# A change to a kernel

A Trainium2 kernel in Tile. Each change is traced through the code before it is run; then its result is given, and at the end why.

## The inputs

From the reference program:

~~~python
kernel_name = 'mk_recurrent_d1_jaxref_r8_1856e0'
~~~

The reference program's inputs, by name, type and shape:

~~~text
L0_attn_x: float32 [2, 1024, 512]
L0_attn_w_qkv: float32 [1536, 512]
L0_attn_b_qkv: float32 [1536]
L0_attn_w_out: float32 [512, 512]
L0_attn_b_out: float32 [512]
L0_ffn_w_gate: float32 [8, 170, 64]
L0_ffn_w_up: float32 [8, 170, 64]
L0_ffn_w_down: float32 [8, 64, 170]
~~~

## The kernel

This version passes the check below. Parts that the changes do not touch are left out, as marked.

~~~python
from contextlib import ExitStack
import numpy as np
import concourse.bass as bass
import concourse.tile as tile
from concourse import mybir
from concourse.masks import make_identity
from concourse._compat import with_exitstack
F32 = mybir.dt.float32
F32R = mybir.dt.float32r
BF16 = mybir.dt.bfloat16
AF = mybir.ActivationFunctionType
ALU = mybir.AluOpType
AX = mybir.AxisListType
PSUM = bass.MemoryType.PSUM
DRAM = bass.MemoryType.DRAM
P = 128
B, S, D = 2, 1024, 512
NT = B * S
H, HD = 32, 16
NG = H // 4
KD = D // P
C8, H8 = D // 8, 170
HID = 8 * H8
NM = (HID + P - 1) // P
EPS = 1e-5
BIG = 1e30
ROW_M, ROW_A = 16, 17
NR = 128
_TRIPLES = [(1, 2, 3), (1, 4, 5), (1, 7, 6), (2, 4, 6), (2, 5, 7), (3, 4, 7), (3, 6, 5)]
# ... lines 30 to 45 left out
TERMS = octonion_terms()
@with_exitstack
def kernel_body(
# ... lines 49 to 57 left out
    wg: bass.AP,
    wu: bass.AP,
    wd: bass.AP,
    cmask: bass.AP,
# ... lines 62 to 65 left out
):
    nc = tc.nc
    NP = NG // 2
    VC = HD + 1
    TT = NT // P
    const = ctx.enter_context(tc.tile_pool(name="const", bufs=1))
    dram = ctx.enter_context(tc.tile_pool(name="dram", bufs=1, space=DRAM))
    spill = ctx.enter_context(tc.tile_pool(name="spill", bufs=2, space=DRAM))
    aw = ctx.enter_context(tc.tile_pool(name="aw", bufs=1))
    wqp = ctx.enter_context(tc.tile_pool(name="wqp", bufs=1))
    stg = ctx.enter_context(tc.tile_pool(name="stg", bufs=2))
    vp = ctx.enter_context(tc.tile_pool(name="vp", bufs=2))
    pp = ctx.enter_context(tc.tile_pool(name="pp", bufs=3))
    op = ctx.enter_context(tc.tile_pool(name="op", bufs=2))
    wk = ctx.enter_context(tc.tile_pool(name="wk", bufs=2))
    ps_e = ctx.enter_context(tc.tile_pool(name="ps_e", bufs=3, space=PSUM))
    ps_x = ctx.enter_context(tc.tile_pool(name="ps_x", bufs=2, space=PSUM))
    ps_o = ctx.enter_context(tc.tile_pool(name="ps_o", bufs=1, space=PSUM))
    ps_m = ctx.enter_context(tc.tile_pool(name="ps_m", bufs=2, space=PSUM))
    ident = const.tile([P, P], F32, name="ident")
    make_identity(nc, ident)
    eps = const.tile([P, 1], F32, name="eps")
    nc.gpsimd.memset(eps, EPS)
    ones = const.tile([64, P], F32, name="ones")
    nc.gpsimd.memset(ones, 1.0)
    xnT = const.tile([P, KD, NT], F32, name="xnT")
    att = dram.tile([TT, P, D], F32, name="att")
    proj = dram.tile([TT, P, D], F32, name="proj")
    al_dram = dram.tile([2, H, S], F32, name="al_dram")
    signs_dram = dram.tile([2, 64, HID], F32, name="signs_dram")
    mw = dram.tile([NM, P, 4, P], F32, name="mw")
    wq_raw, wq_tiles = {}, {}
    def load_wq(gp, eng):
        t = wqp.tile([P, 2, KD, 2, 4, 32], F32, tag="wqr", name=f"wqr_{gp[0]}_{gp[1]}")
        for n in range(2):
            eng.dma_start(
                out=t[:, n].rearrange("p k w h e -> p (k w h e)"), in_=wqk[2 * gp[1] + n]
            )
        wq_raw[gp] = t
    def compact_wq(gp):
        t = wq_raw.pop(gp)
        w = wqp.tile([P, KD, 2, P], F32, tag="wq", name=f"wq_{gp[0]}_{gp[1]}")
        for n in range(2):
            for k in range(KD):
                nc.gpsimd.tensor_copy(
                    w[:, k, :, n * 64 : (n + 1) * 64].rearrange("p w (h d) -> p w h d", d=HD),
                    t[:, n, k, :, :, 0:HD],
                )
        wq_tiles[gp] = w
    q_ring, k_ring = [], []
    def add_ring(pool, qs, ks):
        for n in range(qs):
            q = pool.tile([P, 4, 512], F32R, name=f"q_stack{len(q_ring)}")
            nc.gpsimd.memset(q[64:128].bitcast(F32), 0.0)
            nc.gpsimd.memset(q[64:66].bitcast(F32), 1.0)
            q_ring.append(q)
        for n in range(ks):
            k = pool.tile([P, 4, 512], F32R, name=f"k_stack{len(k_ring)}")
            eng = nc.vector if len(k_ring) < 2 else nc.gpsimd
            eng.memset(k[64:128].bitcast(F32), -1.0)
            k_ring.append(k)
    wv_tiles = {}
    def load_wv(n):
        w = wqp.tile([P, KD, D // 2], F32, tag="wv", name=f"wv_{n}")
        nc.sync.dma_start(
            out=w,
            in_=wv.rearrange("(k p) n -> p k n", p=P)[:, :, n % 2 * 256 : n % 2 * 256 + 256],
        )
        wv_tiles[n] = w
    bqk_sb = aw.tile([P, 2, NP], F32, name="bqk_sb")
    bv_sb = aw.tile([P, D], F32, name="bv_sb")
    mask = aw.tile([P, 512], F32, name="mask")
    bo_sb = aw.tile([P, D], F32, name="bo_sb")
    wo_sb = aw.tile([P, KD, D], F32, name="wo_sb")
    scale = {n: aw.tile([P, 3], F32, name=f"sc_{n}") for n in "gud"}
    early = ctx.enter_context(tc.tile_pool(name="early", bufs=1))
    head = ExitStack()
    tmp = head.enter_context(tc.tile_pool(name="tmp", bufs=2))
    x_tiles = {}
    def load_x(t, eng):
        tag = ("ot", "ot", "oT", "oT", "y", "y", "posb", "scr")[t if t < 8 else t % 6]
        xt = wk.tile([P, D], F32, tag=tag, name=f"xt_{t}", bufs=1 if t in (6, 7) else 2)
        eng.dma_start(out=xt, in_=x[t * P : (t + 1) * P, :])
        x_tiles[t] = xt
    warm = wk.tile([P, 1], F32, tag="sd", name="warm")
    nc.scalar.activation(warm, eps, AF.Sqrt)
    for t in range(8):
        load_x(t, nc.sync)
    load_wq((0, 0), nc.scalar)
    load_wv(0)
    for n in range(2):
        for i in range(4):
            nc.sync.dma_start(
                out=bqk_sb[n * 64 + i * HD : n * 64 + (i + 1) * HD, :, :],
                in_=bqk[i * 32 : i * 32 + HD, :].rearrange(
# ... lines 161 to 163 left out
    al_sb = stg.tile([P, S], F32, tag="st", name="al_sb")[0:H, :]
    nc.gpsimd.dma_start(out=al_sb, in_=calibi)
    nc.gpsimd.dma_start(out=mask, in_=cmask)
    nc.gpsimd.dma_start(out=bv_sb, in_=bv.partition_broadcast(P))
    add_ring(early, 1, 2)
    xn_tiles = {}
    def normal(t):
        xt = x_tiles.pop(t)
        st = wk.tile([P, 6], F32, tag="lst", name=f"lst_{t}")
        nc.vector.bn_stats(st, xt)
        mv = wk.tile([P, 2], F32, tag="mv", name=f"mv_{t}")
        nc.vector.bn_aggr(mv, st)
        sd = wk.tile([P, 1], F32, tag="sd", name=f"sd_{t}")
        nc.scalar.activation(sd, mv[:, 1:2], AF.Sqrt, bias=eps)
        rs = wk.tile([P, 1], F32, tag="rs", name=f"rs_{t}")
        nc.vector.reciprocal(rs, sd)
        nc.vector.tensor_scalar(xt, xt, mv[:, 0:1], rs, ALU.subtract, ALU.mult)
        xn_tiles[t] = xt
    ident16 = aw.tile([P, P], BF16, name="ident16")
    mask16 = aw.tile([P, P], BF16, name="mask16")
    def make_mask():
        make_identity(nc, ident16)
        nc.gpsimd.memset(mask16, 0.0)
        nc.gpsimd.affine_select(
            out=mask16,
            in_=mask16,
            pattern=[[1, P]],
            compare_op=ALU.is_ge,
            fill=-BIG,
            base=0,
            channel_multiplier=-1,
        )
    def pe(ins):
        return tc.keep_in_program_order(ins)
    assert all(j == i ^ k for (i, k), (j, _) in TERMS.items())
    sgn = {n: const.tile([P, 4, 8], F32, name=f"sgn_{n}") for n in "id"}
    def make_signs():
        for n, term in (("i", lambda r, c: TERMS[r, c][1]), ("d", lambda r, c: TERMS[c, r][1])):
            nc.gpsimd.memset(sgn[n], 1.0)
            for row in range(8):
                for col in range(8):
                    if term(row, col) < 0:
                        lo = (row % 2) * 64
                        nc.gpsimd.memset(sgn[n][lo : lo + 64, row // 2, col : col + 1], -1.0)
    w_tiles = {}
    def load_weight(src, name):
        if name == "g":
            w = vp.tile([P, 8, H8], F32, tag="v", name="w_g")
        else:
            w = tmp.tile([P, 8, H8], F32, tag="w", name=f"w_{name}", bufs=1)
        nc.gpsimd.dma_start(out=w[0:64].rearrange("p j o -> p (j o)"), in_=src)
        pairs = src.rearrange("p (j s o) -> p j s o", s=2, o=H8)
        swapped = w[64:128].rearrange("p (j s) o -> p j s o", s=2)
        for n in range(2):
            nc.gpsimd.dma_start(out=swapped[:, :, n, :], in_=pairs[:, :, 1 - n, :])
        w_tiles[name] = w
    def ternary_sum(name):
        w = w_tiles[name][0:64].rearrange("p j o -> p (j o)")
        part = wk.tile([64, 1], F32, tag="wsum", name=f"wsum_{name}")
        nc.vector.tensor_reduce(part, w, AX.X, ALU.add, apply_absolute_value=True)
        w_tiles[name, "sum"] = part
    def ternary_total(name):
        tot = ps_m.tile([P, 512], F32, tag="m", name=f"tot_{name}")
        part = w_tiles.pop((name, "sum"))
        pe(nc.tensor.matmul(tot[:, 0:1], lhsT=ones, rhs=part, start=True, stop=True))
        sc = scale[name]
        n = 1.0 / (64 * HID)
        nc.vector.tensor_scalar_mul(sc[:, 0:1], tot[:, 0:1], n)
        nc.vector.tensor_scalar_mul(sc[:, 1:2], sc[:, 0:1], 0.5)
        nc.vector.tensor_scalar_mul(sc[:, 2:3], sc[:, 0:1], -0.5)
    def ternary_signs(name):
        w = w_tiles[name].rearrange("p j o -> p (j o)")
        sc = scale[name]
        q = tmp.tile([P, HID], F32, tag="m", name=f"q_{name}")
        nc.vector.tensor_scalar(q, w, sc[:, 2:3], None, ALU.is_lt)
        nc.vector.scalar_tensor_tensor(w, w, sc[:, 1:2], q, ALU.is_gt, ALU.subtract)
    def keep_signs(n, name):
        nc.sync.dma_start(
            out=signs_dram[n], in_=w_tiles[name][0:64].rearrange("p j o -> p (j o)")
        )
    nat = {}
    def expand_down(kp, half):
        if half == 0:
            nat[kp] = tmp.tile([P, 8, H8], F32, tag="m", name=f"m_d_{kp}")
        for k in range(4 * half, 4 * half + 4):
            nc.scalar.activation(
                nat[kp][:, k, :],
                w_tiles["d"][:, k ^ kp * 2, :],
                AF.Identity,
                scale=sgn["d"][:, kp, k : k + 1],
            )
    def turn_down(kp, first):
        m = nat[kp].rearrange("p k o -> p (k o)")
        last = min(first + 4, NM)
        pt = ps_m.tile([P, 4, P], F32, tag="m", name=f"ptd_{kp}_{first}")
        for mt in range(first, last):
            fs = min(P, HID - mt * P)
            pe(nc.tensor.transpose(pt[:fs, mt - first, :], m[:, mt * P : mt * P + fs], ident))
        md = wk.tile([P, 4, P], F32R, tag="ot", name=f"md_{kp}_{first}")
        full = min(last, HID // P) - first
        nc.scalar.copy(md[:, 0:full, :], pt[:, 0:full, :])
        nc.gpsimd.dma_start(
            out=mw[first : first + full, :, kp, :].rearrange("m p n -> p m n"),
            in_=md[:, 0:full, :].bitcast(F32),
        )
        if last == NM:
            fs = HID - (NM - 1) * P
            nc.scalar.copy(md[:fs, full, :], pt[:fs, full, :])
            nc.gpsimd.dma_start(out=mw[NM - 1, 0:fs, kp, :], in_=md[:fs, full, :].bitcast(F32))
    def alibi_parts():
        for n in range(2):
            part = tmp.tile([P, 8, H8], F32R, tag="m", name=f"al_{n}")
            part = part.rearrange("p k o -> p (k o)")[0:H, 0:S]
            if n == 0:
                nc.vector.tensor_copy(part, al_sb)
                high = part
            else:
                nc.vector.tensor_tensor(part, al_sb, high.bitcast(F32), ALU.subtract)
            nc.sync.dma_start(out=al_dram[n], in_=part.bitcast(F32))
    def norm_item(t):
        pt = ps_m.tile([P, KD, P], F32, tag="m", name=f"ptx_{t}")
        xn = xn_tiles.pop(t)
        for c in range(KD):
            pe(nc.tensor.transpose(pt[:, c, :], xn[:, c * P : (c + 1) * P], ident))
        nc.scalar.copy(xnT[:, :, t * P : (t + 1) * P], pt)
    def q_of(b, g, half):
        return q_ring[(2 * (b * NG + g) + half) % 4]
    def k_of(b, g, half):
        return k_ring[(2 * (b * NG + g) + half) % 5]
    v_tiles, parts = {}, {}
    def v_items(b, hh):
        box = {}
        def product(kt, c):
            if kt == 0 and c == 0:
                v = vp.tile([P, 8, 16 * VC + 16], F32, tag="v", name=f"v_{b}_{hh}")
                v_tiles[b, hh] = v
                nc.gpsimd.memset(v, 1.0)
            if c == 0:
                box[kt] = ps_m.tile([P, 512], F32, tag="m", name=f"pv_{b}_{hh}_{kt}")
            ps = box[kt]
            pe(
                nc.tensor.matmul(
                    ps[:, 0:256],
                    lhsT=xnT[:, c, b * S + kt * P : b * S + (kt + 1) * P],
                    rhs=wv_tiles[2 * b + hh][:, c, :],
                    start=(c == 0),
                    stop=(c == KD - 1),
                )
            )
            if (kt, c) == (7, KD - 1) and 2 * b + hh < 2 * B - 1:
                load_wv(2 * b + hh + 1)
            if c == KD - 1:
                nc.vector.tensor_tensor(
                    v_tiles[b, hh][:, kt, 0 : 16 * VC].rearrange("p (h e) -> p h e", e=VC)[
                        :, :, 0:HD
                    ],
                    ps[:, 0:256].rearrange("p (h d) -> p h d", d=HD),
                    bv_sb[:, hh * 256 : (hh + 1) * 256].rearrange("p (h d) -> p h d", d=HD),
                    ALU.add,
                )
        return [
            (431, lambda kt=kt, c=c: product(kt, c), "v" if c == KD - 1 else None)
            for kt in range(8)
            for c in range(KD)
        ]
    def qk_items(b, gp):
        box = {}
        def product(which, c, kt):
            if (which, c, kt) == (0, 0, 0):
                if (b, gp) not in wq_tiles:
                    compact_wq((b, gp))
                parts[b, gp] = [
                    spill.tile([2, P, S], F32, tag=f"sp{w}", name=f"sp_{b}_{gp}_{w}")
                    for w in range(2)
                ]
                n = b * NP + gp + 1
                if n < B * NP:
                    load_wq((n // NP, n % NP), nc.gpsimd)
            if kt == 0:
                box["ps"] = ps_m.tile([P, 512], F32, tag="m", name=f"pqk_{b}_{gp}_{which}_{c}")
            ps = box["ps"]
            pe(
                nc.tensor.matmul(
                    ps,
                    lhsT=wq_tiles[b, gp][:, kt, which, :],
                    rhs=xnT[:, kt, b * S + c * 512 : b * S + (c + 1) * 512],
                    start=(kt == 0),
                    stop=(kt == KD - 1),
                )
            )
            if kt < KD - 1:
                return
            bias = bqk_sb[:, which, gp : gp + 1]
            st = stg.tile([P, 2, 512], F32R, tag="st", name=f"st_{b}_{gp}_{which}_{c}")
            nc.scalar.activation(st[:, 0, :], ps, AF.Identity, bias=bias)
            nc.vector.scalar_tensor_tensor(
                st[:, 1, :], ps, bias, st[:, 0, :].bitcast(F32), ALU.add, ALU.subtract
            )
            nc.sync.dma_start(
                out=parts[b, gp][which][:, :, c * 512 : (c + 1) * 512].rearrange(
                    "l p n -> p l n"
                ),
                in_=st.bitcast(F32),
            )
        return [
            (858, lambda w=w, c=c, kt=kt: product(w, c, kt), "qk" if kt == KD - 1 else None)
            for w in range(2)
            for c in range(2)
            for kt in range(KD)
        ]
    def heads(t, l, g, first, n):
        lo = (g % 2) * 64
        return t[l, lo : lo + 64, first : first + n].rearrange("(h d) n -> d h n", d=HD)
    def fill_k(b, g, half):
        k = k_of(b, g, half)
        for r in range(4):
            nc.sync.dma_start(
                out=k[r * HD : (r + 1) * HD].bitcast(F32),
                in_=heads(parts[b, g // 2][1], r % 2, g, half * 512, 512),
            )
        nc.sync.dma_start(
            out=k[64:66].bitcast(F32),
            in_=al_dram[:, 4 * g : 4 * g + 4, half * 512 : half * 512 + 512],
        )
    def fill_q(b, g, half):
        q = q_of(b, g, half)
        for r in range(4):
            nc.sync.dma_start(
                out=q[r * HD : (r + 1) * HD].bitcast(F32),
                in_=heads(parts[b, g // 2][0], r // 2, g, half * 512, 512),
            )
    def max_items(b, g, qc):
        tiles = {}
        def step(tl, i, c):
            if (tl, i, c) == (0, 0, 0):
                tiles["mx"] = wk.tile([P, 4, 4], F32, tag="mx", name=f"mx_{b}_{g}_{qc}")
                tiles["part"] = wk.tile([P, 16], F32, tag="part", name=f"mp_{b}_{g}_{qc}")
            t = 4 * qc + tl
            n = 512 if c < qc else (tl + 1) * P
            ps = ps_x.tile([P, 512], F32, tag="x", name=f"s1_{b}_{g}_{t}_{c}_{i}")
            pe(
                nc.tensor.matmul(
                    ps[:, :n],
                    lhsT=q_of(b, g, qc)[0 : NR - 2, i, tl * P : (tl + 1) * P],
                    rhs=k_of(b, g, c)[0 : NR - 2, i, :n],
                    start=True,
                    stop=True,
                )
            )
            pm = tiles["part"][:, tl * 4 + i : tl * 4 + i + 1]
            if c < qc:
                nc.vector.tensor_reduce(pm, ps, AX.X, ALU.max)
                return
            scr = wk.tile([P, 512], F32, tag="scr", name=f"scr_{b}_{g}_{t}_{i}", bufs=1)
            nc.vector.tensor_tensor_reduce(
                out=scr[:, :n],
                in0=ps[:, :n],
                in1=mask[:, 512 - n : 512],
                scale=1.0,
                scalar=pm if qc else -3.0e38,
                op0=ALU.add,
                op1=ALU.max,
                accum_out=tiles["mx"][:, tl, i : i + 1],
            )
# ... lines 428 to 433 left out
    def split_max(b, g, qc, tiles):
        mx = tiles["mx"]
        rm = wk.tile([P, 4, 4, 2], F32, tag="rm", name=f"rm_{b}_{g}_{qc}")
        tiles["rm"] = rm
        nc.vector.tensor_copy(rm[:, :, :, 0].bitcast(F32R), mx)
        nc.vector.tensor_tensor(rm[:, :, :, 1], mx, rm[:, :, :, 0], ALU.subtract)
    def place_max(b, g, qc, tiles):
        q = q_of(b, g, qc)
        ps = ps_m.tile([P, 512], F32, tag="m", name=f"pm_{b}_{g}_{qc}")
# ... lines 443 to 450 left out
        mr = wk.tile([8, 512], F32R, tag="mr", name=f"mr_{b}_{g}_{qc}", bufs=1)
# ... lines 452 to 458 left out
    def width(qc, kt):
        return 512 - max(0, kt * P - qc * 512)
    def exp_step(b, g, qc, kt, i):
        q, k = q_of(b, g, qc), k_of(b, g, kt // 4)
        if i == 0:
            p_tiles[b, g, qc, kt] = pp.tile(
# ... lines 465 to 467 left out
        ps = ps_e.tile([P, 512], F32, tag="e", name=f"s2_{b}_{g}_{qc}_{kt}_{i}")
# ... lines 469 to 478 left out
    def mask_step(ps):
        pe(nc.tensor.matmul(ps[:, 0:P], lhsT=ident16, rhs=mask16, start=False, stop=True))
    def exp_of(b, g, qc, kt, i, ps):
        w = width(qc, kt)
        nc.scalar.activation(p_tiles[b, g, qc, kt][:, i, :w], ps[:, :w], AF.Exp, scale=0.25)
    def value_step(b, g, qc, kt):
        last = 4 * qc + 3
        if kt == 0:
            po_tiles[b, g, qc] = ps_o.tile([P, 512], F32, tag="po", name=f"po_{b}_{g}_{qc}")
# ... lines 488 to 502 left out
        if kt == last:
            posb = wk.tile([P, 512], F32, tag="posb", name=f"posb_{b}_{g}_{qc}", bufs=1)
            nc.scalar.copy(posb, po)
            po_tiles[b, g, qc] = posb
    def normalise(b, g, qc):
        posb = po_tiles.pop((b, g, qc))
        o = op.tile([P, 4, 64], F32, tag="o", name=f"o_{b}_{g}_{qc}")
        pt = ps_m.tile([P, 4, 4, 32], F32, tag="m", name=f"pt_{b}_{g}_{qc}")
# ... lines 511 to 518 left out
        rl = wk.tile([P, 4, 4, 1], F32, tag="rl", name=f"rl_{b}_{g}_{qc}")
# ... lines 520 to 530 left out
    def out_items(b, qc):
        turned, fetched, box = {}, {}, {}
        def fetch(t):
            ot = wk.tile([P, D], F32, tag="ot", name=f"ot_{b}_{t}")
            nc.sync.dma_start(out=ot, in_=att[b * (S // P) + t])
            fetched[t] = ot
        def turn(t):
            ot = fetched.pop(t)
            turned_out[0] += 1
            pt = ps_m.tile([P, 512], F32, tag="m", name=f"pot_{b}_{t}")
            for c in range(KD):
                pe(
                    nc.tensor.transpose(
                        pt[:, c * P : (c + 1) * P],
                        ot[:, c * P : (c + 1) * P],
                        ident,
                    )
                )
            oT = wk.tile([P, KD, P], F32, tag="oT", name=f"oT_{b}_{t}")
            nc.scalar.copy(oT.rearrange("p c q -> p (c q)"), pt)
            turned[t] = oT
        def product(t, c):
            n = b * (S // P) + t
            if c == 0:
                box["now"] = ps_m.tile([P, 512], F32, tag="m", name=f"pout_{n}")
            ps = box["now"]
            pe(
                nc.tensor.matmul(
# ... lines 559 to 567 left out
            y = wk.tile([P, D], F32, tag="y", name=f"y_{n}")
            nc.vector.tensor_tensor(y, ps, bo_sb, ALU.add)
            nc.sync.dma_start(out=proj[n], in_=y)
        def first():
            fetch(4 * qc)
            fetch(4 * qc + 1)
        def go_on(t):
            if t % 4 < 2:
                fetch(t + 2)
            turn(t + 1)
        items = []
        for t in range(4 * qc, 4 * qc + 4):
            if t % 4 == 0:
                items.append((436, lambda t=t: turn(t), "t"))
            if t % 4 < 3:
                items.append((436, lambda t=t: go_on(t), "t"))
            for c in range(KD):
                items.append(
                    (858, lambda t=t, c=c: product(t, c), "out" if c == KD - 1 else None)
                )
# ... lines 588 to 590 left out
    NU = len(units)
    exps = [(u, kt, i) for u in range(NU) for kt in range(4 * units[u][2] + 4) for i in range(4)]
    vals = [(u, kt) for u in range(NU) for kt in range(4 * units[u][2] + 4)]
    maxs, mtiles = [], []
    for u in range(NU):
        its, t = max_items(*units[u])
        mtiles.append(t)
        maxs += [(u, n, len(its), cost, emit) for n, (cost, emit) in enumerate(its)]
    size = [4 * (1280 + 2048 * qc) for _, _, qc in units]
    at = [sum(size[:u]) for u in range(NU + 1)]
    at += [at[-1] + size[0], at[-1] + 2 * size[0]]
    side = []
    def add(items, first, last, ok):
        first, last = max(first, -1), max(last, -1)
        lo, hi = (at[u] if u >= 0 else int(u * size[1]) for u in (first, last))
        total = sum(it[0] for it in items)
        done = 0
        for it in items:
            side.append((lo + (hi - lo) * done / total, ok, it))
            done += it[0]
    E, V, M = [0], [0], [0]
    stored = {}
    fills = [0]
    fetches, fetched, last_outs = {}, {}, []
    turned_out = [0]
    def unit_of(lst, n):
        return lst[n][0] if n < len(lst) else NU
    for b in range(B):
        for hh in range(2):
            n = 2 * b + hh
            u = 8 * n
            if n == 0:
                continue
            add(
                v_items(b, hh),
                max(u - 7, -1),
                u - 1,
                lambda n=n: n < 2 or unit_of(vals, V[0]) >= 8 * (n - 1),
            )
        for gp in range(2 - 2 * b, NP):
            n = b * NP + gp
            u = 4 * n
            add(
                qk_items(b, gp),
                u - 6 if n > 1 else -1,
                u - 3,
                lambda n=n: n < 2 or fills[0] >= 4 * (2 * n - 2),
            )
        for n, qc in enumerate((0, 1) if b + 1 < B else (1, 0)):
            u = (b + 1) * 2 * NG + n
            first, last = (u - 1, u) if b + 1 == B else (u + 3 + 4 * n, u + 9 + 4 * n)
            its, fetch = out_items(b, qc)
            fetches[b, NG - 1, qc] = fetch
            add(
                its if (b, n) != (B - 1, 1) else last_outs.extend(its) or [],
                first,
                last,
                lambda k=(b, NG - 1, qc): k in fetched and fetched[k] <= now[0],
            )
    order = sorted(range(len(side)), key=lambda n: side[n][0])
    firsts, seen = [], set()
    for n in order:
        if n in seen:
            continue
        k = n
        while k > 0 and side[k - 1][2][2] is None:
            k -= 1
        while True:
            if k not in seen:
                seen.add(k)
                firsts.append(k)
            if side[k][2][2] is not None:
                break
            k += 1
    side = [side[n] for n in firsts]
    lead_in, behind = [], []
    known = {}
    def put(items):
        lead_in.extend((-1, None, it) for it in items)
    def quick(emit):
        lead_in.append((-1, None, (0, emit, "none")))
    def later(emit, model=None, need=None, cost=0, kind="none"):
        behind.append((emit, model, need, cost, kind))
    def set_known(key, t):
        known[key] = t
    def weight(name):
        later(
            lambda: ternary_sum(name),
            lambda: set_known(("s", name), run_dve(now[0], 1600)),
            ("l", name),
        )
        later(lambda: ternary_total(name), None, ("s", name), 60)
        later(
            lambda: ternary_signs(name),
            lambda: set_known(("w", name), run_dve(now[0] + 200, 3000)),
        )
    def spread(kp, half):
        later(
            lambda: expand_down(kp, half),
            lambda: set_known(
                ("e", kp), run_act(max(now[0], known["w", "d"]), 1300)
            ),
        )
    def more_tokens(ts):
        for t in ts:
            later(
                lambda t=t: normal(t),
                lambda t=t: set_known(("n", t), run_dve(now[0], 1600)),
            )
            later(lambda t=t: norm_item(t), None, ("n", t), 436, "t")
    def end_head():
        head.close()
        add_ring(ctx.enter_context(tc.tile_pool(name="late", bufs=1)), 0, 2)
    qk, vs = qk_items(0, 0), v_items(0, 0)
    for t in range(8):
        normal(t)
        if t == 3:
            compact_wq((0, 0))
            alibi_parts()
    known.update({("n", t): 7500 + 1600 * t for t in range(8)})
    known.update({("l", "g"): 40000, ("l", "u"): 44000, ("l", "d"): 50000, "x": 48000})
    add_ring(early, 1, 0)
    make_mask()
    make_signs()
    load_weight(wg, "g")
    load_weight(wu, "u")
    add_ring(early, 2, 1)
    for t in range(8, 14):
        load_x(t, nc.sync)
    later(lambda: nc.gpsimd.dma_start(out=bo_sb, in_=bo.partition_broadcast(P)), None, "x")
    later(lambda: nc.gpsimd.dma_start(out=wo_sb, in_=wo.rearrange("(k p) n -> p k n", p=P)))
    put([(436, lambda t=t: norm_item(t), "t", ("n", t)) for t in range(4)])
    put(qk[0:4] + qk[8:12])
    put([(436, lambda t=t: norm_item(t), "t", ("n", t)) for t in range(4, 8)])
    put(qk[4:8] + qk[12:16])
    due = [int(size[0] * n / len(vs)) for n in range(len(vs))]
    lead_in += [(d // 4, None, it) for d, it in zip(due, vs)]
    head_v = len(lead_in)
    lead_in += [(size[0] + 4 * d, None, it) for d, it in zip(due[::2], qk_items(0, 1))]
    weight("g")
    later(lambda: keep_signs(0, "g"))
    weight("u")
    later(lambda: keep_signs(1, "u"))
    later(lambda: load_weight(wd, "d"))
    more_tokens(range(8, 14))
    later(lambda: [load_x(t, nc.sync) for t in range(14, 16)])
    weight("d")
    spread(0, 0)
    spread(0, 1)
    for kp in range(4):
        for half in range(2):
            if kp < 3:
                spread(kp + 1, half)
        for f in range(0, NM, 4):
            later(lambda kp=kp, f=f: turn_down(kp, f), None, ("e", kp), 436, "t")
    later(end_head)
    more_tokens(range(14, 16))
    side = [(d, ok or (lambda: True), it) for d, ok, it in lead_in + side]
    done_qk = [0]
    SWITCH = {
        ("R", "V"): 95,
        ("F", "V"): 95,
        ("B", "V"): 95,
        ("V", "R"): 200,
        ("V", "F"): 100,
        ("V", "B"): 95,
# ... lines 757 to 761 left out
    SOON = 80
    RUN = 1800
    HELD = 1e12
    now, kind = [0.0], ["F"]
    act, dve = [0.0], [0.0]
    e_free, x_free, m_free = [0.0] * 3, [0.0] * 2, [0.0] * 2
    o_free = [0.0]
    p_ready, placed, fill_at = {}, {}, []
    link = [0.0]
    turns, norms, masks = [], [], []
    S_ = [0]
    def take(pool):
        pool.sort()
        return pool
    def run_pe(k, ready, cost):
        now[0] = max(ready, now[0] + SWITCH.get((kind[0], k), 0)) + cost
        kind[0] = k
    def run_act(t, cost):
        act[0] = max(act[0], t) + cost
        return act[0]
    def run_dve(t, cost):
        dve[0] = max(dve[0], t) + cost
        return dve[0]
    qk_done = []
    def try_fill():
        n, part = divmod(fills[0], 4)
        if n >= B * NG or len(qk_done) <= (n // 2 + 1 if n > 1 else part // 2):
            return
        if (2 * n + part // 2) % 5 >= len(k_ring):
            return
        if unit_of(exps, E[0]) < 2 * (n - 2) + (0, 1, 2, 2)[part]:
            return
        (fill_q if part % 2 else fill_k)(n // NG, n % NG, part // 2)
        fills[0] += 1
        link[0] = max(now[0], link[0], qk_done[n // 2 + 1 if n > 1 else part // 2]) + 4500
        fill_at.append(link[0] + 2500)
    def try_fetch():
        for n, k in enumerate(fetches):
            if k in fetched or k not in stored or stored[k] > now[0]:
                continue
            if turned_out[0] == 4 * n:
                fetches[k]()
                fetched[k] = now[0] + 6000
    def next_max(pos):
        if M[0] == len(maxs):
            return []
        u, n, count, cost, emit = maxs[M[0]]
        fill = 4 * (u // 2) + 1 + 2 * units[u][2]
        if fills[0] <= fill or n == 0 and u >= 2 and u - 2 not in placed:
            return []
        def go():
            emit()
            M[0] += 1
            run_pe("R", ready, max(cost * 0.417 + 18, 108))
            full = cost == 512 and units[u][2] == 1 and n // 4 % 2 == 0
            end = run_dve(now[0] + 150, 600 if full else cost * 1.0 + 220)
            take(x_free)[0] = end + 60
            if n == count - 1:
                split_max(*units[u], mtiles[u])
                turns.append((u, run_dve(end, 400) + 100))
        mpos = at[u] + (at[u + 1] - at[u]) * n / count
        lead = size[1] + size[0] * 0.6
        ready = max(fill_at[fill], min(x_free))
        return [(ready, 4 if mpos < pos + lead else 5.5, 0, go)]
    def next_exp():
        if E[0] == len(exps):
            return []
        u, kt, i = exps[E[0]]
        if u not in placed or V[0] < E[0] // 4 - 2:
            return []
        def after(ps):
            exp_of(*units[u], kt, i, ps)
            end = run_act(now[0] + 150, width(units[u][2], kt) * 0.84 + 80)
            e_free[e_free.index(HELD)] = end + 60
            if i == 3:
                p_ready[u, kt] = end + 60
        def go():
            ps = exp_step(*units[u], kt, i)
            E[0] += 1
            run_pe("R", ready, max(width(units[u][2], kt) * 0.417 + 18, 108))
            take(e_free)[0] = HELD
            if kt < 4 * units[u][2]:
                after(ps)
            else:
                masks.append((ps, after))
        ready = max(placed[u] if kt == 0 and i == 0 else 0, min(e_free))
        return [(ready, 5, 0, go)] if ready < HELD else []
    def next_turn():
        found = []
        if turns:
            u, t = turns[0]
            def go(u=u):
                turns.pop(0)
                place_max(*units[u], mtiles[u])
                run_pe("F", ready, 436)
                take(m_free)[0] = run_act(now[0] + 150, 500)
                placed[u] = m_free[0] + 3500
            ready = max(t, min(m_free))
            found.append((ready, 1, 0, go))
        if norms:
            u, t = norms[0]
            def go(u=u):
                norms.pop(0)
                normalise(*units[u])
                run_pe("F", t2, 436)
                take(m_free)[0] = run_dve(now[0] + 150, 600)
                stored[units[u]] = m_free[0] + 5000
            t2 = max(t, min(m_free))
            found.append((t2, 2, 0, go))
        return [f for f in found if f[0] < HELD]
    def next_value():
        if V[0] == len(vals) or vals[V[0]] not in p_ready or not V[0] and S_[0] < head_v:
            return []
        u, kt = vals[V[0]]
        def go():
            value_step(*units[u], kt)
            V[0] += 1
            run_pe("V", ready, width(units[u][2], kt) * 1.668 + 40)
            if kt == 4 * units[u][2] + 3:
                o_free[0] = run_act(now[0] + 200, 500)
                norms.append((u, o_free[0] + 100))
        ready = max(p_ready[u, kt], o_free[0] if kt == 0 else 0)
        if kt % 2 == 0 and E[0] < len(exps) and E[0] // 4 < V[0] + 3:
            ready = max(ready, p_ready.get((u, kt + 1), HELD) - 800)
        return [(ready, 0, 0, go)] if ready < HELD else []
    def next_side(pos):
        if S_[0] == len(side):
            return []
        due, ok, (cost, emit, what, *need) = side[S_[0]]
        if not ok():
            return []
        def go():
            emit()
            S_[0] += 1
            if cost:
                run_pe("F", ready, cost)
            if what == "none":
                return
            if HELD not in m_free:
                take(m_free)[0] = HELD
            if what is None:
                return
            if what == "v":
                end = run_dve(now[0] + 150, 350)
            elif what == "qk":
                end = run_dve(run_act(now[0] + 150, 600), 700)
                done_qk[0] += 1
                if done_qk[0] == 2 or done_qk[0] % 4 == 0:
                    qk_done.append(end + 4000)
            elif what == "t":
                end = run_act(now[0] + 150, 500)
            else:
                end = run_dve(now[0] + 150, 600)
            m_free[m_free.index(HELD)] = end + 60
        ready = 0 if HELD in m_free or not cost else min(m_free)
        for k in need:
            ready = max(ready, known[k] + 100)
        return [(ready, 3 if pos >= due else 7, cost, go)]
    def next_behind():
        while behind and not behind[0][3] and known.get(behind[0][2], 0) <= now[0]:
            emit, model = behind.pop(0)[:2]
            emit()
            if model:
                model()
        if not behind or not behind[0][3]:
            return []
        emit, model, need, cost, what = behind[0]
        def go():
            behind.pop(0)
            emit()
            run_pe("F", ready, cost)
            if what == "t":
                take(m_free)[0] = run_act(now[0] + 150, 500)
        ready = max(known[need] + 100, 0 if what == "none" and HELD in m_free else min(m_free))
        return [(ready, 4.5, 0, go)] if ready < HELD else []
    def step():
        pos = at[NU + 1]
        if E[0] < len(exps):
            u, kt, i = exps[E[0]]
            pos = at[u] + sum(4 * width(units[u][2], k) for k in range(kt)) + i * width(
                units[u][2], kt
            )
        def soon(found):
            return [f for f in found if f[0] <= now[0] + SOON and f[1] < 7]
        scores = next_max(pos) + next_exp()
        scores.sort(key=lambda f: (max(f[0], now[0] + SOON), f[1]))
        if kind[0] == "R" and soon(scores):
            scores[0][3]()
            return True
        if masks:
            run_pe("B", 0, 60)
            ps, after = masks.pop(0)
            mask_step(ps)
            after(ps)
            return True
        rest = next_value() + next_turn() + next_side(pos) + next_behind()
        rest.sort(key=lambda f: (max(f[0], now[0] + SOON), f[1]))
        if soon(rest) and (left[0] > 0 or not soon(scores)):
            left[0] -= rest[0][2]
            rest[0][3]()
            return True
        left[0] = RUN
        found = soon(scores) or scores + rest
        if not found:
            return False
        min(found, key=lambda f: (f[0] + (300 if f[1] == 7 else 0), f[1]))[3]()
        return True
    w_again = []
    def fetch_signs():
        w_again.append(wqp.tile([P, 8, H8], F32, tag="wqr", name="w_again_0"))
        w_again.append(vp.tile([P, 8, H8], F32, tag="v", name="w_again_1"))
        for n, w in enumerate(w_again):
            pairs = signs_dram[n].rearrange("p (j s o) -> p j s o", s=2, o=H8)
            swapped = w[64:128].rearrange("p (j s) o -> p j s o", s=2)
            nc.sync.dma_start(out=w[0:64].rearrange("p j o -> p (j o)"), in_=signs_dram[n])
            for m in range(2):
                nc.sync.dma_start(out=swapped[:, :, m, :], in_=pairs[:, :, 1 - m, :])
    left = [RUN]
    while E[0] < len(exps) or V[0] < len(vals) or S_[0] < len(side) or norms or behind:
        try_fill()
        try_fetch()
        if not w_again and unit_of(exps, E[0]) >= NU - 5:
            fetch_signs()
        if not step():
            now[0] += 500
            assert now[0] < 1e8
    fw = []
    for t in [
        k_ring[2],
        k_ring[3],
        k_ring[4],
        q_ring[3],
        k_ring[1],
        q_ring[2],
        k_ring[0],
        vp.tile([P, 4, 3 * P], F32R, tag="v", name="fw_7"),
    ] + [pp.tile([P, 4, 512], F32R, tag="p", name=f"fw_{n}") for n in (8, 9, 10)]:
        t = t.rearrange("p h n -> p (h n)")[:, 0 : 12 * P]
        fw.append(t.rearrange("p (s n) -> p s n", n=P))
    halves, downs = {}, {}
    def split(tb):
# ... lines 1003 to 1005 left out
        else:
            if "odd" not in halves:
                halves["odd"] = (
                    wqp.tile([P, KD, 512], F32R, tag="wqr", name="xh_odd"),
                    vp.tile([P, KD, 512], F32R, tag="v", name="xl_odd"),
# ... lines 1011 to 1015 left out
    def load_fw(mt):
        fs = min(P, HID - mt * P)
        nc.sync.dma_start(out=fw[mt][:fs, 8:12, :].bitcast(F32), in_=mw[mt, 0:fs])
    def expand_in(mt):
        fs = min(P, HID - mt * P)
        for n in range(2):
            for kt in range(KD):
                f = 0
                while f < fs:
                    k, o = divmod(mt * P + f, H8)
                    size = min(fs - f, H8 - o)
                    dst = fw[mt][:, 4 * n + kt, f : f + size]
                    src = w_again[n][:, k ^ kt * 2, o : o + size]
                    sign = sgn["i"][:, kt, k : k + 1]
                    if n:
                        nc.vector.tensor_scalar_mul(dst, src, sign)
                    else:
                        nc.scalar.activation(dst, src, AF.Identity, scale=sign)
                    f += size
    def gate_up(tb, mt):
        fs = min(P, HID - mt * P)
        pg = ps_x.tile([P, 512], F32, tag="x", name=f"pg_{tb}_{mt}")
        pu = ps_x.tile([P, 512], F32, tag="x", name=f"pu_{tb}_{mt}")
        for n0, ps in ((0, pg), (4, pu)):
            for kt in range(KD):
                for n, part in enumerate(halves[tb]):
                    pe(
                        nc.tensor.matmul(
                            ps[:fs, :],
                            lhsT=fw[mt][:, n0 + kt, 0:fs],
                            rhs=part[:, kt, :],
                            start=(kt == 0 and n == 0),
                            stop=(kt == KD - 1 and n == 1),
                        )
                    )
        sg = wk.tile([P, 512], F32, tag="oT", name=f"sg_{tb}_{mt}")
        nc.scalar.activation(sg[:fs, :], pg[:fs, :], AF.Silu, scale=scale["g"][:fs, 0:1])
        h = wk.tile([P, 512], F32, tag="y", name=f"h_{tb}_{mt}")
# ... lines 1054 to 1056 left out
        home, tag = (wqp, "wq") if (tb * NM + mt) % 3 == 2 else (stg, "st")
        hs = home.tile([P, 2, 512], F32R, tag=tag, name=f"hs_{tb}_{mt}")
# ... lines 1059 to 1061 left out
    def down(tb, mts):
        if mts[0] == 0:
            homes = [(ps_m, "m")] * 2 if tb % 2 else [(ps_e, "e"), (ps_o, "po")]
            homes += [(ps_e, "e")] * 2
            downs[tb] = [
                home.tile([P, 512], F32, tag=tag, name=f"pd_{tb}_{st}")
# ... lines 1068 to 1070 left out
        for st, pd in enumerate(downs[tb]):
# ... lines 1072 to 1085 left out
        for st, pd in enumerate(downs[tb]):
            n = tb * 4 + st
            ga = wk.tile([P, D], F32, tag="oT", name=f"ga_{n}")
            nc.scalar.activation(ga, pd, AF.Silu, scale=scale["d"][:, 0:1])
            y = wk.tile([P, D], F32, tag="y", name=f"y2_{n}")
# ... lines 1091 to 1094 left out
    def load_rest(tb):
        s_tiles[:] = [bv_sb, mask] + [
            wk.tile([P, D], F32, tag=tag, name=f"s_{tag}_{tb}", bufs=1) for tag in ("scr", "posb")
        ]
        for st in range(4):
            nc.sync.dma_start(out=s_tiles[st], in_=proj[tb * 4 + st])
        nc.sync.dma_start(
            out=wo_sb,
            in_=x[tb * 512 : (tb + 1) * 512, :].rearrange("(s p) n -> p s n", p=P),
        )
# ... lines 1105 to 1133 left out
    pos = np.arange(1 - S, 1, dtype=np.float32)
# ... lines 1135 to 1174 left out
def kernel(**inputs):
# ... lines 1176 to 1179 left out
    for name, v in _layout(inputs).items():
        v = np.ascontiguousarray(v)
        arrays[f"in_{name}_dram"] = v
        args.append(
            nc.dram_tensor(
# ... lines 1185 to 1187 left out
    args.append(nc.dram_tensor("out_0_dram", (NT, D), F32, kind="ExternalOutput").ap())
# ... lines 1189 to 1193 left out
~~~

## The check

Each version is built for the chip and then run in the instruction-level simulator with its race detector on. The run must end, and the outputs must be finite and agree with the reference within bounds. A version can fail by a data race, a semaphore race, a deadlock, NaN or inf, wrong values, a read of memory that it has not written, or a refusal by the build. The simulator fills memory that was never written with NaN and refuses most reads of bytes that still belong to an earlier tile. Tile gives a tile its slot at its first write; tiles of one tag take their slots in the order in which the code first writes them, while other ready work may be reordered; a deadlock over slots is found when the kernel is built.

## Change 1, to the kernel above

~~~diff
--- before.py
+++ after.py
@@ -140,7 +140,7 @@
     scale = {n: aw.tile([P, 3], F32, name=f"sc_{n}") for n in "gud"}
     early = ctx.enter_context(tc.tile_pool(name="early", bufs=1))
     head = ExitStack()
-    tmp = head.enter_context(tc.tile_pool(name="tmp", bufs=2))
+    tmp = head.enter_context(tc.tile_pool(name="tmp", bufs=1))
     x_tiles = {}
     def load_x(t, eng):
         tag = ("ot", "ot", "oT", "oT", "y", "y", "posb", "scr")[t if t < 8 else t % 6]
@@ -207,10 +207,7 @@
                         nc.gpsimd.memset(sgn[n][lo : lo + 64, row // 2, col : col + 1], -1.0)
     w_tiles = {}
     def load_weight(src, name):
-        if name == "g":
-            w = vp.tile([P, 8, H8], F32, tag="v", name="w_g")
-        else:
-            w = tmp.tile([P, 8, H8], F32, tag="w", name=f"w_{name}", bufs=1)
+        w = vp.tile([P, 8, H8], F32, tag="v", name=f"w_{name}")
         nc.gpsimd.dma_start(out=w[0:64].rearrange("p j o -> p (j o)"), in_=src)
         pairs = src.rearrange("p (j s o) -> p j s o", s=2, o=H8)
         swapped = w[64:128].rearrange("p (j s) o -> p j s o", s=2)
@@ -272,8 +269,8 @@
             nc.gpsimd.dma_start(out=mw[NM - 1, 0:fs, kp, :], in_=md[:fs, full, :].bitcast(F32))
     def alibi_parts():
         for n in range(2):
-            part = tmp.tile([P, 8, H8], F32R, tag="m", name=f"al_{n}")
-            part = part.rearrange("p k o -> p (k o)")[0:H, 0:S]
+            home, tag = (stg, "st") if n else (tmp, "m")
+            part = home.tile([P, S], F32R, tag=tag, name=f"al_{n}")[0:H, :]
             if n == 0:
                 nc.vector.tensor_copy(part, al_sb)
                 high = part
@@ -623,7 +620,7 @@
                 continue
             add(
                 v_items(b, hh),
-                max(u - 7, -1),
+                u - 4,
                 u - 1,
                 lambda n=n: n < 2 or unit_of(vals, V[0]) >= 8 * (n - 1),
             )
@@ -670,9 +667,10 @@
     def quick(emit):
         lead_in.append((-1, None, (0, emit, "none")))
     def later(emit, model=None, need=None, cost=0, kind="none"):
-        behind.append((emit, model, need, cost, kind))
+        behind.append((emit, model, need, cost, kind, int(begin[0] * (size[0] + size[1]) / 2)))
     def set_known(key, t):
         known[key] = t
+    begin = [0]
     def weight(name):
         later(
             lambda: ternary_sum(name),
@@ -700,7 +698,7 @@
             later(lambda t=t: norm_item(t), None, ("n", t), 436, "t")
     def end_head():
         head.close()
-        add_ring(ctx.enter_context(tc.tile_pool(name="late", bufs=1)), 0, 2)
+        add_ring(ctx.enter_context(tc.tile_pool(name="late", bufs=1)), 0, 1)
     qk, vs = qk_items(0, 0), v_items(0, 0)
     for t in range(8):
         normal(t)
@@ -713,8 +711,7 @@
     make_mask()
     make_signs()
     load_weight(wg, "g")
-    load_weight(wu, "u")
-    add_ring(early, 2, 1)
+    add_ring(early, 2, 2)
     for t in range(8, 14):
         load_x(t, nc.sync)
     later(lambda: nc.gpsimd.dma_start(out=bo_sb, in_=bo.partition_broadcast(P)), None, "x")
@@ -729,22 +726,25 @@
     lead_in += [(size[0] + 4 * d, None, it) for d, it in zip(due[::2], qk_items(0, 1))]
     weight("g")
     later(lambda: keep_signs(0, "g"))
+    later(lambda: load_weight(wu, "u"))
+    begin[0] = 0.6
     weight("u")
     later(lambda: keep_signs(1, "u"))
     later(lambda: load_weight(wd, "d"))
-    more_tokens(range(8, 14))
-    later(lambda: [load_x(t, nc.sync) for t in range(14, 16)])
+    begin[0] = 1.2
     weight("d")
-    spread(0, 0)
-    spread(0, 1)
     for kp in range(4):
-        for half in range(2):
-            if kp < 3:
-                spread(kp + 1, half)
+        begin[0] = 1.4 + 0.3 * kp
+        spread(kp, 0)
+        spread(kp, 1)
         for f in range(0, NM, 4):
             later(lambda kp=kp, f=f: turn_down(kp, f), None, ("e", kp), 436, "t")
     later(end_head)
-    more_tokens(range(14, 16))
+    for t in range(8, 16):
+        begin[0] = t - 4
+        if t == 8:
+            later(lambda: [load_x(t, nc.sync) for t in range(14, 16)])
+        more_tokens([t])
     side = [(d, ok or (lambda: True), it) for d, ok, it in lead_in + side]
     done_qk = [0]
     SWITCH = {
@@ -917,23 +917,24 @@
         for k in need:
             ready = max(ready, known[k] + 100)
         return [(ready, 3 if pos >= due else 7, cost, go)]
-    def next_behind():
-        while behind and not behind[0][3] and known.get(behind[0][2], 0) <= now[0]:
-            emit, model = behind.pop(0)[:2]
+    def next_behind(pos):
+        if not behind or behind[0][5] > pos:
+            return []
+        emit, model, need, cost, what, _ = behind[0]
+        def go():
+            behind.pop(0)
             emit()
             if model:
                 model()
-        if not behind or not behind[0][3]:
-            return []
-        emit, model, need, cost, what = behind[0]
-        def go():
-            behind.pop(0)
-            emit()
+            if not cost:
+                return
             run_pe("F", ready, cost)
             if what == "t":
                 take(m_free)[0] = run_act(now[0] + 150, 500)
-        ready = max(known[need] + 100, 0 if what == "none" and HELD in m_free else min(m_free))
-        return [(ready, 4.5, 0, go)] if ready < HELD else []
+        ready = known.get(need, 0) + 100
+        if cost:
+            ready = max(ready, 0 if what == "none" and HELD in m_free else min(m_free))
+        return [(ready, 0.5 if not cost else 4.5, 0, go)] if ready < HELD else []
     def step():
         pos = at[NU + 1]
         if E[0] < len(exps):
@@ -954,7 +955,7 @@
             mask_step(ps)
             after(ps)
             return True
-        rest = next_value() + next_turn() + next_side(pos) + next_behind()
+        rest = next_value() + next_turn() + next_side(pos) + next_behind(pos)
         rest.sort(key=lambda f: (max(f[0], now[0] + SOON), f[1]))
         if soon(rest) and (left[0] > 0 or not soon(scores)):
             left[0] -= rest[0][2]
~~~

### Trace

1. The hunks in order, without judgement.
- `tmp` goes from `bufs=2` to `bufs=1`; this touches tag "m" in SBUF.
- `load_weight`: w_g, w_u and w_d all come from `vp`, tag "v" (2 slots), and tag "w" goes away.
- `alibi_parts`: al_0 stays in `tmp` "m" and al_1 moves to `stg` "st", both `[P, S]`.
- `v_items` for n ≥ 1 starts at `u - 4` instead of `max(u - 7, -1)`.
- `later` stores a sixth field, a start position from `begin[0]`.
- `end_head` adds one k ring tile instead of two; the `early` ring gets 2 q and 2 k instead of 2 and 1; `load_weight(wu, "u")` leaves the prologue.
- The `behind` list is reordered: `load_weight(wu)` follows `keep_signs(0, "g")`, each `spread(kp, 0/1)` stands directly before its `turn_down(kp, ·)`, and `more_tokens` for 8 to 15 comes after all `turn_down` items and after `end_head`.
- `next_behind(pos)` takes one item at a time and is gated by position.

2. Space. A k stack is 4·512·4 = 8192 B per partition and an "m" tile 8·170·4 = 5440 B. Before: `tmp` held 2·5440 + 5440 = 16320 B, and later two late k stacks 16384 B. After: one more early stack, 8192 B, plus max(5440, 8192) = 8192 B, so 16384 B. The peak is equal. In `vp` the weight is 5440 B and the v tile 8·288·4 = 9216 B, so the slot does not grow. This closes.

3. Ring sizes. k tiles: 2 at first, 2 more, then 1 late, so 5 in all, and `k_of` takes `% 5`. q tiles: 1 + 1 + 2 = 4. `try_fill` returns while `(2 * n + part // 2) % 5 >= len(k_ring)`, so index 4 is not touched until `end_head` has run. This closes.

4. Alibi tiles. "st" is first written by al_sb and then by al_1, which fills the second slot; qk tiles follow. al_1 reads al_sb and al_0, both written before, and its DMA to `al_dram[1]` is its last reader. Nothing later in tag order is needed to release either slot. The bytes are 1024·4 = 4096 B, which fits the "st" slot of 2·512·4. VectorE writes SBUF here, so the operands are legal. Closed.

5. Tag "m" of `tmp` with one slot. First writes run al_0, q_g, q_u, q_d, m_d_0, m_d_1, m_d_2, m_d_3. Does m_d_1 have to exist before m_d_0 is finished? The new loop issues both halves of `spread(kp)` and then `turn_down(kp, 0)`, `(kp, 4)`, `(kp, 8)` (NM = 11), before `spread(kp + 1)`. Taken alone, each tile has its last reader before the next one is written, so one slot suffices.

6. Tag "v". First writes: w_g, v_0_0, w_u, w_d, then v_0_1, if the side list keeps to its due positions. w_u takes w_g's slot after `keep_signs(0, "g")`, and w_d takes w_u's. The last spread begins at 2.3·9216 = 21196, while v_0_1 is due from at[4] = 36864. An early v_0_1 is allowed by `n < 2`, but only at rank 7. The exact emission order rests on the timing model; this stays a possible weakness, not a finding.

7. Who else uses the tag of the tiles that `turn_down` writes? It writes `md = wk.tile([P, 4, P], F32R, tag="ot", name=f"md_{kp}_{first}")`, with `wk` at two slots. `load_x` picks its tag by `("ot", "ot", "oT", "oT", "y", "y", "posb", "scr")[t if t < 8 else t % 6]`. For the second batch: t = 8 and 9 give "oT", 10 and 11 give "y", 12 % 6 = 0 and 13 % 6 = 1 both give "ot".

8. When are xt_12 and xt_13 written? `for t in range(8, 14): load_x(t, nc.sync)` still stands in the prologue. Order of first writes in "ot": xt_0, xt_1, xt_12, xt_13, md_0_0, md_0_4, md_0_8. xt_0 and xt_1 are released by `norm_item(0)` and `norm_item(1)` in the lead-in, so xt_12 and xt_13 then hold both slots.

9. What releases xt_12? `normal(12)` reads it and rewrites it in place, and `norm_item(12)` transposes it into ptx_12. Before the change `more_tokens(range(8, 14))` stood ahead of `weight("d")` and of every `turn_down`, so both slots were free when md_0_0 was written. Now it stands behind all twelve `turn_down` items and `end_head`, with `begin[0] = t - 4`, which is 8 for t = 12 against 1.4 for kp = 0. `next_behind` serves only `behind[0]`, so no token item can overtake.

10. Could a reorder free the slot? `normal(12)` runs on VectorE and ScalarE and might move up. The transposes of `norm_item(12)` cannot pass those of `turn_down`: both go through `pe(...)`, which is `tc.keep_in_program_order`.
- ptd_0_0 is written into a `ps_m` slot; its reader is `nc.scalar.copy(md[:, 0:full, :], ...)`, which needs an "ot" slot held by xt_12 or xt_13.
- ptd_0_4 takes the other `ps_m` slot and is held likewise by md_0_4.
- ptd_0_8 needs a third `ps_m` slot; there are two, so its transposes wait. Any other "m" tile written in between, by a projection or `place_max`, waits too.
- ptx_12 comes later in PE order and in the "m" order, so it is never written, xt_12 is never released, and md_0_0 is never written.
The cycle is closed: md_0_0 → release of xt_12 → transposes of ptx_12 → ptd_0_8 → release of ptd_0_0 → md_0_0.

11. Does another user break it? Output tiles `ot_{b}_{t}` come after md in the tag. The evacuation of ptd must be by ScalarE or VectorE, since the Trainium skill (PSUM) says DMA and GpSimd cannot touch PSUM, and the only evacuation printed is the copy into md. So no other path frees the bank.

12. Omitted lines in `place_max`, `normalise` and `product` do not bear on this cycle; `turn_down`, `load_x`, `norm_item` and the `behind` list are printed whole. Step 6 is only possible, while steps 7 to 10 hold for every order the emission model can choose, since the `behind` list is served in sequence. The forecast is a slot deadlock over tag "ot", found when the kernel is built.

Verdict before the run: it deadlocks (chance of passing: 4 in 100).

### Result

The version deadlocked.

~~~text
DeadlockException: Deadlock detected!
Tile xt_14_1874 (needed by I-1875, InstDMACopy from kernel.py::148) is waiting for a slot of tag 'oT' of pool 'wk' (bufs=2); all of that tag's slots are held by xt_8_340, xt_9_342.
Tile wv_2_1976 (needed by I-1977, InstDMACopy from kernel.py::130) is waiting for a slot of tag 'wv' of pool 'wqp' (bufs=1); all of that tag's slots are held by wv_1_588.
Tile wqr_1_1_3161 (needed by I-3162, InstDMACopy from kernel.py::101) is waiting for a slot of tag 'wqr' of pool 'wqp' (bufs=1); all of that tag's slots are held by wqr_1_0_1906.
Tile wq_1_0_3150 (needed by I-3151, InstTensorCopy from kernel.py::110) is waiting for a slot of tag 'wq' of pool 'wqp' (bufs=1); all of that tag's slots are held by wq_0_3_1895.
Tile v_0_1_1098 (needed by I-1099, InstMemset from kernel.py::297) is waiting for a slot of tag 'v' of pool 'vp' (bufs=2); all of that tag's slots are held by v_0_0_455, w_d_1054.
Tile pv_0_1_2_1204 (needed by I-1205, InstMatmult from kernel.py::302) is waiting for a slot of tag 'm' of pool 'ps_m' (bufs=2); all of that tag's slots are held by pv_0_1_0_1100, pv_0_1_1_1190.
Tile m_d_1_1267 (needed by I-1268, InstActivation from kernel.py::246) is waiting for a slot of tag 'm' of pool 'tmp' (bufs=1); all of that tag's slots are held by m_d_0_1160.
If the tiles on a line above must be live at the same time, raise bufs= for their tag or give some of them another tag.
  line 1190, in kernel: with tile.TileContext(nc) as tc:
~~~

## Trying a fix

`v_0_1` waits on `w_d`; `m_d_1` waits on `m_d_0`; `pv_0_1_2` waits on `pv_0_1_0` and `pv_0_1_1`, evacuated into `v_0_1`. The `m_d_0` transposes follow in PE and `ps_m` order, so `w_d` is never released. Step 6 left this possible: `n < 2` admits `v_items(0, 1)` before the spreads, now that `w_d` uses tag "v". The guard must wait for `end_head`, visible as five k tiles. Steps 7 to 10 give a second fault, in tag "ot": load tokens 12 and 13 after `turn_down`. `xt_14` also waits on `xt_8`; load it after tokens 8 and 9. The same early emission threatens batch 1: `c == 1` of `qk_items(1, 0)` starts at 98048, token 15 at 101376. Both product lists must await an empty `behind`.

~~~diff
--- before.py
+++ after.py
@@ -623,5 +623,7 @@
                 u - 4,
                 u - 1,
-                lambda n=n: n < 2 or unit_of(vals, V[0]) >= 8 * (n - 1),
+                lambda n=n: len(k_ring) == 5
+                if n < 2
+                else not behind and unit_of(vals, V[0]) >= 8 * (n - 1),
             )
         for gp in range(2 - 2 * b, NP):
@@ -632,5 +634,5 @@
                 u - 6 if n > 1 else -1,
                 u - 3,
-                lambda n=n: n < 2 or fills[0] >= 4 * (2 * n - 2),
+                lambda n=n: fills[0] >= 4 * (2 * n - 2) and (n < NP or not behind),
             )
         for n, qc in enumerate((0, 1) if b + 1 < B else (1, 0)):
@@ -713,5 +715,5 @@
     load_weight(wg, "g")
     add_ring(early, 2, 2)
-    for t in range(8, 14):
+    for t in range(8, 12):
         load_x(t, nc.sync)
     later(lambda: nc.gpsimd.dma_start(out=bo_sb, in_=bo.partition_broadcast(P)), None, "x")
@@ -743,6 +745,6 @@
     for t in range(8, 16):
         begin[0] = t - 4
-        if t == 8:
-            later(lambda: [load_x(t, nc.sync) for t in range(14, 16)])
+        if t in (8, 10):
+            later(lambda t=t: [load_x(t + k, nc.sync) for k in (4, 5)])
         more_tokens([t])
     side = [(d, ok or (lambda: True), it) for d, ok, it in lead_in + side]
~~~

All readers of `w_d` now precede `v_0_1`, and the "ot" order becomes `md` tiles, then `xt_12` and `xt_13`. Batch 1 projections follow every write of `xnT`. The guards could stall the side list, but `end_head` needs only position 21196 and the last token 101376, both reachable with work listed earlier. Space is unchanged. The remaining risk is a late `v_1_0` or a fault resting on left-out lines; it looks smaller than the chance of success. Chance of passing: 80 in 100.

The patched version passed the check.

The pass shows that the build now ends and the outputs agree; it was not run on a chip. The patch cures the reported fault. No run tested the "ot", `xt_14` or batch 1 edits alone, so those faults are not proven. It gives up the early load of tokens 12 and 13 and early batch 1 products: `not behind` also holds `c == 0`, which needs only tokens 8 to 11. The positions named in the try take `units` to alternate `qc` 0 and 1; the lines that build `units` are left out.

## Why change 1 failed

The rule is the check's slot rule: tiles of one tag are first written in code order, and each waits for the slot that it takes. That wait never ends where the last reader of the tile in the slot itself depends on the waiting work and no other slot of the tag can come free. Here the later readers of `w_d` write `m_d_1` and its successors, which need the transposes of `m_d_0`, and those need a `ps_m` slot that only a write into `v_0_1` frees. Before the change `w_d` had tag "w" in `tmp`, so the guard `n < 2` never had to protect it. Now `len(k_ring) == 5` does, since `end_head` is queued behind every `spread` and `turn_down`.

On a chip. The build stops while the instructions are being ordered, so no program exists and nothing reaches a chip.

The trace in hindsight. The forecast of a deadlock was right, but the cycle that step 12 blamed is not the one reported: no line of the message waits on tag "ot". Step 6 held the real pair and left it as "a possible weakness, not a finding". Step 5's claim, "Taken alone", omitted `ps_m`, where the cycle closes. Step 10's premise that `ptd_0_0` gets a `ps_m` slot is not what the message shows: both are held by value products. So step 12's claim that steps 7 to 10 hold for every emission order is false as well. Where the value products do not stop the build first, the "ot" cycle of steps 7 to 10 follows from the printed lines, but it was not run separately; the patched version removes it by loading tokens 12 and 13 after the `turn_down` items. The trace also did not compare the batch 1 projections with the moved tokens whose part of `xnT` they read.

To carry over. When a long-lived tile is moved into a pool tag shared with side work, check whether the guard that admits that work (here `n < 2`) lets the next tile of the tag be written before the moved tile's last reader, and whether that reader needs a PSUM slot the waiting work holds.
